# Front end of the layernorm, transpose and V-projection phase: staged weight loads, a fourth input buffer, and a pipelined statistics chain

A Trainium2 kernel in raw Bass for eight cores, reviewed for correctness before it was run.

## The reference

~~~python
import numpy as np
import jax
import jax.numpy as jnp
def _softmax(x, axis=-1):
    return jax.nn.softmax(x, axis=axis)
def _gelu(x):
    return jax.nn.gelu(x, approximate=True)
def _silu(x):
    return jax.nn.silu(x)
def _sigmoid(x):
    return jax.nn.sigmoid(x)
def _layernorm(x, axis=-1, eps=1e-5):
    m = jnp.mean(x, axis=axis, keepdims=True)
    v = jnp.var(x, axis=axis, keepdims=True)
    return (x - m) / jnp.sqrt(v + eps)
def _scatter_add(tgt, idx, src, axis=0):
    return tgt.at[idx].add(src)
def _segment_sum(src, seg, n):
    return jax.ops.segment_sum(src, seg, n)
kernel_name = 'mk_sandwich_d1_jaxref_2048_765626'
def setup_inputs(seed: int = 0):
    np.random.seed(seed)
    _w = jnp.asarray
    def _L0_attn_setup():
        import jax, jax.numpy as jnp
        import numpy as np
        D_MODEL = 2048
        N_HEADS = 16
        HEAD_DIM = D_MODEL // N_HEADS
        B, T = (2, 2048)
        key = jax.random.key(seed)
        ks = jax.random.split(key, 9)
        s = 0.02
        x = jax.random.normal(ks[0], (B, T, D_MODEL), dtype=jnp.float32)
        Wq = jax.random.normal(ks[1], (N_HEADS, D_MODEL, HEAD_DIM), dtype=jnp.float32) * s
        bq = jax.random.normal(ks[2], (N_HEADS, HEAD_DIM), dtype=jnp.float32) * s
        Wk = jax.random.normal(ks[3], (N_HEADS, D_MODEL, HEAD_DIM), dtype=jnp.float32) * s
        bk = jax.random.normal(ks[4], (N_HEADS, HEAD_DIM), dtype=jnp.float32) * s
        Wv = jax.random.normal(ks[5], (N_HEADS, D_MODEL, HEAD_DIM), dtype=jnp.float32) * s
        bv = jax.random.normal(ks[6], (N_HEADS, HEAD_DIM), dtype=jnp.float32) * s
        Wo = jax.random.normal(ks[7], (D_MODEL, D_MODEL), dtype=jnp.float32) * s
        bo = jax.random.normal(ks[8], (D_MODEL,), dtype=jnp.float32) * s
        return {'x': x, 'Wq': Wq, 'bq': bq, 'Wk': Wk, 'bk': bk, 'Wv': Wv, 'bv': bv, 'Wo': Wo, 'bo': bo}
    _L0_attn_in = _L0_attn_setup()
    def _L0_ffn_setup():
        import jax, jax.numpy as jnp
        import numpy as np
        EPS = 1e-07
        def per_token_quant_int8(x, eps=EPS):
            absmax = jnp.max(jnp.abs(x), axis=-1, keepdims=True)
            scale = jnp.maximum(absmax, eps) / 127.0
            q = jnp.clip(jnp.round(x / scale), -128, 127).astype(jnp.int8)
            return (q, scale)
        key = jax.random.key(seed)
        k1, k2, k3, k4 = jax.random.split(key, 4)
        B, S, IN, OUT = (4, 4096, 2048, 2048)
        x = jax.random.normal(k1, (B, S, IN), dtype=jnp.float32)
        weight = jax.random.randint(k2, (OUT, IN), -127, 128, dtype=jnp.int32).astype(jnp.int8)
        w_scale = jax.random.uniform(k3, (OUT, 1), dtype=jnp.float32) * 0.01 + 0.0001
        bias = jax.random.normal(k4, (OUT,), dtype=jnp.float32)
        return {'x': x, 'weight': weight, 'w_scale': w_scale, 'bias': bias}
    _L0_ffn_in = _L0_ffn_setup()
    _d = {
        "L0_attn_x": _L0_attn_in["x"],
        "L0_attn_Wq": _L0_attn_in["Wq"],
        "L0_attn_bq": _L0_attn_in["bq"],
        "L0_attn_Wk": _L0_attn_in["Wk"],
        "L0_attn_bk": _L0_attn_in["bk"],
        "L0_attn_Wv": _L0_attn_in["Wv"],
        "L0_attn_bv": _L0_attn_in["bv"],
        "L0_attn_Wo": _L0_attn_in["Wo"],
        "L0_attn_bo": _L0_attn_in["bo"],
        "L0_ffn_weight": _L0_ffn_in["weight"],
        "L0_ffn_w_scale": _L0_ffn_in["w_scale"],
        "L0_ffn_bias": _L0_ffn_in["bias"],
    }
    _x0 = _d["L0_attn_x"]
    _d["L0_attn_x"] = jax.random.normal(jax.random.fold_in(jax.random.key(seed), 1), (4, 4096, 2048), dtype=_x0.dtype)
    del _x0
    return _d
def reference(L0_attn_x, L0_attn_Wq, L0_attn_bq, L0_attn_Wk, L0_attn_bk, L0_attn_Wv, L0_attn_bv, L0_attn_Wo, L0_attn_bo, L0_ffn_weight, L0_ffn_w_scale, L0_ffn_bias):
    def _L0_attn_ref(x, Wq, bq, Wk, bk, Wv, bv, Wo, bo):
        import jax, jax.numpy as jnp
        import numpy as np
        D_MODEL = 2048
        N_HEADS = 16
        HEAD_DIM = D_MODEL // N_HEADS
        B, T = (2, 2048)
        Bn, Tn, C = x.shape
        H, _, D = Wq.shape
        scale = D ** (-0.5)
        q = jnp.einsum('btc,hcd->bhtd', x, Wq) + bq[None, :, None, :]
        k = jnp.einsum('btc,hcd->bhtd', x, Wk) + bk[None, :, None, :]
        v = jnp.einsum('btc,hcd->bhtd', x, Wv) + bv[None, :, None, :]
        scores = jnp.einsum('bhtd,bhsd->bhts', q, k) * scale
        neg = jnp.finfo(scores.dtype).min
        causal = jnp.triu(jnp.full((Tn, Tn), neg, dtype=scores.dtype), k=1)
        probs = jax.nn.softmax(scores + causal, axis=-1)
        y = jnp.einsum('bhts,bhsd->bhtd', probs, v)
        y = y.transpose(0, 2, 1, 3).reshape(Bn, Tn, H * D)
        return y @ Wo + bo
    def _L0_ffn_ref(x, weight, w_scale, bias):
        import jax, jax.numpy as jnp
        import numpy as np
        EPS = 1e-07
        def per_token_quant_int8(x, eps=EPS):
            absmax = jnp.max(jnp.abs(x), axis=-1, keepdims=True)
            scale = jnp.maximum(absmax, eps) / 127.0
            q = jnp.clip(jnp.round(x / scale), -128, 127).astype(jnp.int8)
            return (q, scale)
        q, in_scale = per_token_quant_int8(x)
        acc = jnp.einsum('bsk,nk->bsn', q, weight, preferred_element_type=jnp.int32)
        out = acc.astype(jnp.float32) * in_scale * w_scale[:, 0] + bias
        return out.astype(jnp.float16)
    x = L0_attn_x
    x = x + _layernorm(_L0_attn_ref(_layernorm(x, axis=-1), L0_attn_Wq, L0_attn_bq, L0_attn_Wk, L0_attn_bk, L0_attn_Wv, L0_attn_bv, L0_attn_Wo, L0_attn_bo), axis=-1)
    x = x + _layernorm(_L0_ffn_ref(_layernorm(x, axis=-1), L0_ffn_weight, L0_ffn_w_scale, L0_ffn_bias), axis=-1)
    return x
~~~

## The kernel before

This version passed the check below.

Parts that the change does not touch are left out, as marked.

~~~python
import contextlib
import numpy as np
import ml_dtypes
import concourse.bass as bass
import concourse.mybir as mybir
from concourse.bass_utils import run_bass_kernel_spmd
F32 = mybir.dt.float32
BF16 = mybir.dt.bfloat16
I8 = mybir.dt.int8
ALU = mybir.AluOpType
AF = mybir.ActivationFunctionType
AX = mybir.AxisListType
LN_EPS = 1e-5
Q_EPS = 1e-7
ROUND = 12582912.0
T, C, H, D = 4096, 2048, 16, 128
NT = T // 128
KC = C // 128
NG = 4
SCALE = float(D) ** -0.5
LAG = 3
END = 10
RP = 16
SB = 10
V2_AT = 10
class Plan:
    def __init__(self, tiles, chunks, queries, jobs, rounds, copies, o_from):
        self.tiles, self.chunks, self.queries, self.jobs = tiles, chunks, queries, jobs
        self.rounds, self.copies = rounds, copies
        self.NK, self.NC = len(tiles), len(queries)
        self.q0 = queries[0][0]
        self.NQ = sum(n for _, n in queries)
        self.NJ = len(jobs)
        self.job_of = {job: j for j, job in enumerate(jobs)}
        self.last_k = max(j for j, (kind, _) in enumerate(jobs) if kind == "k")
        self.keys = []
        for a, n in queries:
            seen = [(s, 0, False) for s in range(self.NK) if tiles[s] < tiles[a]]
            self.keys.append(seen + [(a + i, i, True) for i in range(n)])
        self.steps = [(c, v) + k for c, ks in enumerate(self.keys) for v, k in enumerate(ks)]
        self.N = len(self.steps)
        self.first = [0]
        for ks in self.keys:
            self.first.append(self.first[-1] + len(ks))
        self.groups = [1 if ks[1][1] else 4 for ks in self.keys]
        self.masks = [0]
        for k in self.steps:
# ... lines 48 to 142 left out
    def bounded_before(self, h, j):
# ... lines 144 to 146 left out
        return max(before) if before else None
    def xt(self, t, kc):
        a, n = next((a, n) for a, n in self.chunks if a <= t < a + n)
        return a * 128 * KC + kc * n * 128 + (t - a) * 128
    def frees(self, lo, hi):
        of = [j for j, (kind, c) in enumerate(self.jobs)
              for a, n in [(self.queries if kind == "q" else self.chunks)[c]]
              for x, m in self.chunks if x <= a < x + m
              if x * 128 * KC < hi and (x + m) * 128 * KC > lo]
        return max(of) if of else None
EVEN = [(0, 3), (3, 3), (6, 3), (9, 4), (13, 4), (17, 4)]
PLANS = [
# ... lines 159 to 166 left out
          ("k", 0), ("k", 1), ("k", 2), ("q", 1), ("q", 2)],
         [[7, 6, 5, 4], [3, 0, 1, 2]], False, 46),
]
NKM = max(p.NK for p in PLANS)
NQM = max(p.NQ for p in PLANS)
NCM = max(p.NC for p in PLANS)
KQ = max(p.NK + p.NQ for p in PLANS) * 128
SEMS = (["id_in", "const_in", "cst", "wqk0", "wqk1"]
        + ["wv%d%d" % (s, k) for s in range(2) for k in range(4)] + ["bv%d" % g for g in range(NG)]
        + ["x_in%d" % i for i in range(3)]
        + ["bn_a", "ve_a", "sd_a", "rs_a", "nm_a", "ln_a", "tp_mm", "tp_ev"]
        + ["job_mm", "job_ev"] + ["vs%d" % i for i in range(4)] + ["vl0", "vl1"]
        + ["sq_ok", "misc_mm", "misc_rd", "kr_ok", "km_ok", "bt_ok", "pw_ok", "negb_ok"]
        + ["s_mm", "exp_ok", "mask_ok", "pv_mm", "den_mm", "hi_ok", "lo_ok", "rec_ok", "yc_ok", "y_ev"]
        + ["ys%d" % i for i in range(4)]
        + ["wo%d" % i for i in range(4)] + ["w8%d" % i for i in range(4)]
        + ["cw_in", "cf_in", "bo_in", "bo_a", "bo_ok", "yj0", "yj1", "xc0", "xc1", "xc2", "xc3"]
        + ["o_mm", "bn_o", "bn_c", "bn_l", "ag_a", "ag_c", "mv_c", "ve_c", "sd_c", "rs_c", "nm_c",
           "ln2", "x1_ok", "ln3", "am_ok", "sc_ok", "rc_ok", "qt_ok", "qn_ok", "qx0", "qx1",
           "f_mm", "f_ev", "fb_ok", "ln4", "res_ok", "tl_f", "tl_b", "ln5", "tl_ok",
           "out0", "out1", "out2", "out3", "out_l"])
class Seen:
    def __init__(self, eng, sems):
        self.eng, self.sems, self.top = eng, sems, {}
    def wait_ge(self, name, value):
        if value > self.top.get(name, 0):
            self.top[name] = value
            self.eng.wait_ge(self.sems[name], value)
def build_nc():
# ... lines 196 to 198 left out
    def dram(name, shape, dtype, kind=None):
        return (nc.dram_tensor(name, shape, dtype, kind=kind) if kind else
                nc.dram_tensor(name, shape, dtype)).ap()
    x_seq = dram("x_seq", [T, C], F32, "ExternalInput")
    wq_p = dram("wq_p", [H, 128, C], F32, "ExternalInput")
    wk_p = dram("wk_p", [H, 128, C], F32, "ExternalInput")
    wv_p = dram("wv_p", [NG, 128, KC * 512], F32, "ExternalInput")
    wo_p = dram("wo_p", [4, 128, KC * 512], F32, "ExternalInput")
    w8_p = dram("w8_p", [4, 128, KC * 512], I8, "ExternalInput")
    bqk_cols = dram("bqk_cols", [D, 2 * H], F32, "ExternalInput")
    bv_b = dram("bv_b", [128, C], F32, "ExternalInput")
# ... lines 210 to 217 left out
    with contextlib.ExitStack() as top:
        S = {k: top.enter_context(nc.semaphore(k)) for k in SEMS}
        base = 8448
        area = base + 2 * KC * T
        KB = 1024
        def at(name, shape, dtype, off):
            return nc.alloc_sbuf_tensor_at(name, shape, dtype, offset=off)
        xT = at("xT", [128, KC * T], BF16, base)
        small = area
        tri = at("tri", [128, 128], BF16, small + 256)
        ident = at("ident", [128, 128], BF16, small)
        sel1 = at("sel1", [128, 128], BF16, small + 512)
        ones = at("ones", [128, 128], BF16, small + 768)
        sel2 = at("sel2", [128, 128], BF16, small + 1024)
        sel4 = at("sel4", [128, 128], BF16, small + 1280)
        bqk = at("bqk", [128, 2 * H], F32, small + 1536)
        bn6 = at("bn6", [128, 4, 6], F32, small + 1664)
        mv = at("mv", [128, 2], F32, small + 1760)
        c_ve = at("c_ve", [128, 1], F32, small + 1792)
        c_sd = at("c_sd", [128, 1], F32, small + 1824)
        c_rs = at("c_rs", [128, 4], F32, small + 1856)
        c_nm = at("c_nm", [128, 4], F32, small + 1888)
        kr = at("kr", [128, 2], F32, small + 1920)
        kq4 = at("kq4", [128, 4], F32, small + 1952)
        km1 = at("km1", [128, 1], F32, small + 1984)
        km = at("km", [128, 2], F32, small + 2016)
        qm = at("qm", [128, NCM], F32, small + 2048)
        bt = at("bt", [128, 1], F32, small + 2080)
        pw = at("pw", [128, 1], F32, small + 2112)
        half = at("half", [128, 1], F32, small + 2144)
        negb = at("negb", [128, 2 * NCM], F32, small + 2496)
        d_am = at("d_am", [128, 1], F32, small + 2208)
        r127 = at("r127", [128, 1], F32, small + 2240)
        c127 = at("c127", [128, 1], F32, small + 2272)
        rnd = at("rnd", [128, 1], F32, small + 2304)
        insc = at("insc", [128, NQM], F32, small + 2560)
        d_rc = at("d_rc", [128, 2], F32, small + 2432)
        eps = at("eps", [128, 1], F32, small + 2464)
        A = area + 3 * KB
        wv = [at("wv%d" % s, [128, KC, 512], BF16, A + 16 * KB * s) for s in range(2)]
        xin = at("xin", [128, 3, C], F32, A + 32 * KB)
        xln = at("xln", [128, 2, C], BF16, A + 56 * KB)
        vst = at("vst", [128, 4, 512], BF16, A + 64 * KB)
        bvb = at("bvb", [128, C], F32, A + 68 * KB)
        wqk = [at("wqk0", [128, 2, KC, 128], BF16, A + 76 * KB),
               at("wqk1", [128, 2, KC, 128], BF16, A + 68 * KB)]
        v_sb = [at("v_sb%d" % p, [128, NKM, 128], BF16, A + 8 * KB * p) for p in range(2)]
        kq = [at("kq0", [128, KQ], BF16, A + 32 * KB), at("kq1", [128, KQ], BF16, A + 16 * KB)]
        yT = at("yT", [128, 4, 512], BF16, A + 27 * KB)
        sqk = at("sqk", [128, 4, 512], BF16, A + 43 * KB)
# ... lines 268 to 270 left out
        P = at("P", [128, RP, 512], BF16, A + 50 * KB)
# ... lines 272 to 291 left out
        with nc.psum_tensor("tp", [128, 4, 1024], BF16) as tp:
            pass
        ps = top.enter_context(nc.psum_tensor("ps", [128, 8, 512], F32))
        S_BANK, Y_BANK, DEN, MISC, JOB = 0, 2, 4, 5, 6
        def xt_cols(pl, t0, n, kc):
            o = pl.xt(t0, kc)
            return xT[:, o:o + n * 128]
# ... lines 299 to 307 left out
        def q_cols(pl, h, a, n):
            o = (pl.NK + a - pl.q0) * 128
            return kq[h % 2][:, o:o + n * 128]
        def wo_cols(n, kc):
            o = (7 - n) * KC * 512 + kc * 512
            return xT[:, o:o + 512]
        def w8_cols(n, kc):
            o = (3 - n) * KC * 512 + kc * 512
            return xT[:, o:o + 512]
# ... lines 317 to 325 left out
        def sync_program(sp, pl):
            w = Seen(sp, S)
            NK, NQ, NC, N = pl.NK, pl.NQ, pl.NC, pl.N
            def load_y(j):
                c = next(c for c, (a, m) in enumerate(pl.queries) if j < a - pl.q0 + m)
                if j >= 2:
                    w.wait_ge("o_mm", 4 * (j - 1))
                else:
                    w.wait_ge("s_mm", (H - 1) * N)
# ... lines 335 to 338 left out
            def load_xc(j):
# ... lines 340 to 343 left out
                t = pl.q0 + j
                sp.dma_start(out=x1[j % 4][:, :], in_=x_seq[t * 128:(t + 1) * 128, :]
                             ).then_inc(S["xc%d" % (j % 4)], 16)
            def transpose(j):
                w.wait_ge("qn_ok", j + 1)
                if j >= NQ - 2:
                    w.wait_ge("o_mm", 4 * NQ)
                elif j >= 1:
                    w.wait_ge("f_mm", 4 * j)
                else:
                    w.wait_ge("y_ev", H * NC)
                sp.dma_start_transpose(out=qx(pl, j)[:, :, :], in_=qn[:, :]
                                       ).then_inc(S["qx%d" % (j % 2)], 16)
            def load_x(t):
                if t >= 3:
                    w.wait_ge("ln_a", t - 2)
                sp.dma_start(out=xin[:, t % 3, :], in_=x_seq[t * 128:(t + 1) * 128, :]
                             ).then_inc(S["x_in%d" % (t % 3)], 16)
            def store_v(g, t):
                n = pl.v_no[(g, t)]
                w.wait_ge("job_ev", pl.job_no[("v", g, t)] + 1)
                sp.dma_start(out=v_g[g, t * 128:(t + 1) * 128, :], in_=vst[:, n % 4, :]
                             ).then_inc(S["vs%d" % (n % 4)], 16)
            def load_bv(g):
                sp.dma_start(out=bvb[:, g * 512:(g + 1) * 512], in_=bv_b[:, g * 512:(g + 1) * 512]
                             ).then_inc(S["bv%d" % g], 16)
            load_x(0)
            sp.dma_start(out=ident[:, :], in_=masks_in[:, 0:128]).then_inc(S["id_in"], 16)
            load_x(1)
            load_bv(0)
            load_x(2)
            sp.dma_start(out=tri[:, :], in_=masks_in[:, 128:256]).then_inc(S["const_in"], 16)
            sp.dma_start(out=bqk[:, :], in_=bqk_cols).then_inc(S["const_in"], 16)
            load_x(3)
            for t in range(NK):
                if t + 4 < NK:
                    load_x(t + 4)
                if 4 <= t < 4 + NG - 1:
                    load_bv(t - 3)
                store_v(0, t)
                if t >= V2_AT:
                    store_v(1, t)
            for t in range(V2_AT):
                store_v(1, t)
            for g in range(2, NG):
                for t in range(NK):
                    store_v(g, t)
# ... lines 391 to 393 left out
            for h in range(H):
                if h >= 1 and h + 1 < H:
                    load_v(sp, w, pl, h + 1)
                if h == H - 2:
                    w.wait_ge("job_mm", pl.kq_end[H - 2])
                    sp.dma_start(out=bof[0:1, :], in_=bo_row).then_inc(S["bo_in"], 16)
                    sp.dma_start(out=bof[32:33, :], in_=bo_row).then_inc(S["bo_in"], 16)
                for c, (a, m) in enumerate(pl.queries):
                    n = h * pl.NC + c
                    if h == H - 1 and c == NC - 1:
# ... lines 404 to 460 left out
        def gpsimd_program(g, pl):
            w = Seen(g, S)
            NC, N = pl.NC, pl.N
            def load_wv(grp, k):
                s = grp % 2
                g.dma_start(out=wv[s][:, 4 * k:4 * k + 4, :],
                            in_=wv_p[grp, :, k * 2048:(k + 1) * 2048]
                            ).then_inc(S["wv%d%d" % (s, k)], 16)
            def load_wqk(h):
                p = 0 if h == 0 else (h - 1) % 2
# ... lines 471 to 480 left out
            def bound(h, c):
# ... lines 482 to 484 left out
                if n >= 1:
                    w.wait_ge("pw_ok", n)
                g.tensor_tensor(bt[:, :], qm[:, c:c + 1], km[:, h % 2:h % 2 + 1], ALU.mult
                                ).then_inc(S["bt_ok"], 1)
                w.wait_ge("bt_ok", n + 1)
                if n >= 1:
                    w.wait_ge("negb_ok", n)
                g.tensor_tensor(pw[:, :], bt[:, :], half[:, :], ALU.pow).then_inc(S["pw_ok"], 1)
                w.wait_ge("pw_ok", n + 1)
                if h >= 2:
                    w.wait_ge("exp_ok", (h - 1) * N)
                s = (h % 2) * NC + c
                g.tensor_scalar(negb[:, s:s + 1], pw[:, :], -SCALE, None, ALU.mult
                                ).then_inc(S["negb_ok"], 1)
            bound_order = pl.bound_order
            w.wait_ge("x_in0", 16)
            for k in range(4):
                load_wv(0, k)
            for k in range(4):
                w.wait_ge("ln_a", 1 + 2 * k)
                load_wv(1, k)
            load_wqk(0)
            for grp in range(2, NG):
                w.wait_ge("job_mm", pl.v_end[grp - 2])
                for k in range(4):
                    load_wv(grp, k)
            w.wait_ge("cst", 1)
            for c in bound_order:
                bound(0, c)
            load_wqk(1)
            for h in range(H):
                if h + 2 < H:
                    load_wqk(h + 2)
                if h + 1 == H - 1:
                    for n in range(4):
                        o = (7 - n) * KC * 512
                        j = pl.frees(o, o + KC * 512)
                        if j is not None:
                            w.wait_ge("job_mm", pl.job_no[("kq", H - 1, j)] + 1)
                        for k in range(4):
# ... lines 525 to 551 left out
            for j in range(pl.NQ - 1):
                for n in range(4):
                    part = ffn(pl, j)[:, n * 512:(n + 1) * 512]
                    w.wait_ge("f_ev", 4 * j + n + 1)
                    g.tensor_tensor(part, part, fb[:, n * 512:(n + 1) * 512], ALU.add
                                    ).then_inc(S["fb_ok"], 1)
        def tensor_program(pe, pl):
            w = Seen(pe, S)
            NK, NQ, NJ, NC, N = pl.NK, pl.NQ, pl.NJ, pl.NC, pl.N
            def transposes(t):
                w.wait_ge("ln_a", t + 1)
                for u in (2 * t, 2 * t + 1):
                    if u >= 4:
                        w.wait_ge("tp_ev", u - 3)
                    for k in range(8):
                        kc = (u % 2) * 8 + k
                        mm = pe.transpose(tp[:, u % 4, k * 128:(k + 1) * 128],
                                          xln[:, t % 2, kc * 128:(kc + 1) * 128], ident[:, :])
                    mm.then_inc(S["tp_mm"], 1)
            def open_job(job):
                if job >= 2:
                    w.wait_ge("job_ev", job - 1)
                return JOB + job % 2
            def v_job(grp, t):
                b = open_job(pl.job_no[("v", grp, t)])
                w.wait_ge("tp_ev", 2 * t + 2)
                for kc in range(KC):
                    w.wait_ge("wv%d%d" % (grp % 2, kc // 4), 16 * (grp // 2 + 1))
                    mm = pe.matmul(ps[:, b, :], xt_cols(pl, t, 1, kc), wv[grp % 2][:, kc, :],
                                   start=(kc == 0), stop=(kc == KC - 1))
                mm.then_inc(S["job_mm"], 1)
            def kq_matmul(h, m):
                j, kc = m // 16, m % 16
                kind, c = pl.jobs[j]
                a, n = (pl.queries if kind == "q" else pl.chunks)[c]
                p = 0 if h == 0 else (h - 1) % 2
                job = pl.job_no[("kq", h, j)]
                if kc == 0:
                    open_job(job)
                    w.wait_ge("wqk%d" % p, 32 * ((h + 1) // 2 + 1 if p == 0 else h // 2))
                mm = pe.matmul(ps[:, JOB + job % 2, 0:n * 128],
                               wqk[p][:, 0 if kind == "q" else 1, kc, :],
                               xt_cols(pl, a, n, kc), start=(kc == 0), stop=(kc == 15))
                if kc == 15:
                    mm.then_inc(S["job_mm"], 1)
            def open_misc(*use):
# ... lines 598 to 626 left out
            def values(s):
# ... lines 628 to 635 left out
                if v == 0:
                    w.wait_ge("vl%d" % (h % 2), 16 * (h // 2 + 1))
                    if n >= 2:
                        w.wait_ge("yc_ok" if pl.copies else "y_ev", n - 1)
                pe.matmul(ps[:, Y_BANK + n % 2, q0 * 128:m], v_sb[h % 2][:, kt, :],
                          P[:, s % RP, q0 * 128:m], start=(v == 0),
# ... lines 642 to 663 left out
            def o_matmul(m):
# ... lines 665 to 678 left out
                if k == H:
                    mm.then_inc(S["o_mm"], 1)
            w.wait_ge("id_in", 16)
            transposes(0)
# ... lines 683 to 688 left out
            for t in range(V2_AT):
                v_job(1, t)
            w.wait_ge("cst", 1)
            for j in range(NJ):
                for kc in range(KC):
# ... lines 694 to 721 left out
            for kind, j in tile_order(pl):
                if kind == "o":
# ... lines 724 to 728 left out
                    for n in range(4):
# ... lines 730 to 733 left out
                        for hc in range(H):
                            mm = pe.matmul(ps[:, n, :], yj[:, j % 2, hc, :], wo_cols(n, hc),
                                           start=False, stop=(hc == H - 1))
                        mm.then_inc(S["o_mm"], 1)
                else:
                    w.wait_ge("qx%d" % (j % 2), 16 * (j // 2 + 1))
                    if j == 0:
# ... lines 741 to 745 left out
                    for n in range(4):
                        w.wait_ge("w8%d" % n, 16)
                        if 1 <= j < NQ - 1:
                            w.wait_ge("f_ev", 4 * (j - 1) + n + 1)
                        for kc in range(KC):
                            mm = pe.matmul(ps[:, n if j == NQ - 1 else 4 + n, :],
                                           qx(pl, j)[:, kc, :], w8_cols(n, kc),
                                           start=(kc == 0), stop=(kc == KC - 1))
                        mm.then_inc(S["f_mm"], 1)
        def scalar_program(a, pl):
            w = Seen(a, S)
            NK, NQ, NC, N = pl.NK, pl.NQ, pl.NC, pl.N
            for t in range(NK):
                w.wait_ge("ve_a", t + 1)
                if t >= 1:
                    w.wait_ge("rs_a", t)
                a.activation(c_sd[:, :], c_ve[:, :], AF.Sqrt).then_inc(S["sd_a"], 1)
                w.wait_ge("nm_a", t + 1)
                if t >= 2:
                    w.wait_ge("tp_mm", 2 * (t - 1))
                w.wait_ge("x_in%d" % (t % 3), 16 * (t // 3 + 1))
                a.activation(xln[:, t % 2, :], xin[:, t % 3, :], AF.Identity,
                             bias=c_nm[:, t % 4:t % 4 + 1], scale=c_rs[:, t % 4:t % 4 + 1]
                             ).then_inc(S["ln_a"], 1)
                for u in (2 * t, 2 * t + 1):
                    w.wait_ge("tp_mm", u + 1)
                    a.activation(xt_half(pl, t, u % 2),
                                 tp[:, u % 4, :].rearrange("p (k n) -> p k n", n=128), AF.Copy
                                 ).then_inc(S["tp_ev"], 1)
            def copy_values(h, c):
                n, m = h * NC + c, 128 * pl.queries[c][1]
                w.wait_ge("pv_mm", h * N + pl.first[c + 1])
                if n >= 2:
                    w.wait_ge("y_ev", n - 1)
                a.activation(ysb[n % 2][:, 0:m], ps[:, Y_BANK + n % 2, 0:m], AF.Copy
                             ).then_inc(S["yc_ok"], 1)
            for s in range(H * N):
                h, i = s // N, s % N
                c, v, _, q0, _ = pl.steps[i]
# ... lines 785 to 788 left out
                if s < RP:
                    for r in range(4):
                        w.wait_ge("vs%d" % r, 16 * len(range(r, NG * NK, 4)))
                else:
                    r = s - RP
                    w.wait_ge("pv_mm", r + 1)
                    w.wait_ge("den_mm", (r // N) * pl.NB + pl.batch[r % N] + 1)
                k = (h % 2) * NC + c
                a.activation(P[:, s % RP, q0 * 128:m], ps[:, S_BANK + s % 2, q0 * 128:m],
                             AF.Exp, bias=negb[:, k:k + 1], scale=SCALE).then_inc(S["exp_ok"], 1)
                if pl.copy_due(s):
                    copy_values(*pl.copy_due(s))
            def deviation(i):
                w.wait_ge("ve_c", i + 1)
                if i >= 1:
                    w.wait_ge("rs_c", i)
                a.activation(c_sd[:, :], c_ve[:, :], AF.Sqrt).then_inc(S["sd_c"], 1)
            def quantize(j):
                w.wait_ge("rc_ok", j + 1)
                a.activation(wrk[:, :], wrk[:, :], AF.Identity, bias=rnd[:, :],
                             scale=d_rc[:, j % 2:j % 2 + 1]).then_inc(S["qt_ok"], 1)
            def last_norm(j, i):
                deviation(i)
                w.wait_ge("nm_c", i + 1)
                w.wait_ge("fb_ok", 4 * j + 4)
                a.activation(ffn(pl, j)[:, :], ffn(pl, j)[:, :], AF.Identity,
                             bias=c_nm[:, i % 4:i % 4 + 1],
                             scale=c_rs[:, i % 4:i % 4 + 1]).then_inc(S["ln4"], 1)
            i = 0
            for j in range(NQ + 2):
# ... lines 819 to 823 left out
                if j < NQ:
                    deviation(i)
                    w.wait_ge("nm_c", i + 1)
                    if j >= 1:
                        w.wait_ge("qn_ok", j)
# ... lines 829 to 831 left out
                    a.activation(wrk[:, :], src, AF.Identity, bias=c_nm[:, i % 4:i % 4 + 1],
                                 scale=c_rs[:, i % 4:i % 4 + 1]).then_inc(S["ln2"], 1)
                    if j == 0:
                        for s in range(H * N, H * N + LAG + 1):
# ... lines 836 to 838 left out
                    deviation(i)
                    w.wait_ge("nm_c", i + 1)
                    w.wait_ge("x1_ok", j + 1)
                    a.activation(wrk[:, :], x1[j % 4][:, :], AF.Identity,
                                 bias=c_nm[:, i % 4:i % 4 + 1],
                                 scale=c_rs[:, i % 4:i % 4 + 1]).then_inc(S["ln3"], 1)
                    i += 1
            deviation(i)
            w.wait_ge("nm_c", i + 1)
            for n in range(4):
                w.wait_ge("tl_b", n + 1)
                a.activation(wrk[:, n * 512:(n + 1) * 512], wrk[:, n * 512:(n + 1) * 512],
                             AF.Identity, bias=c_nm[:, i % 4:i % 4 + 1],
                             scale=c_rs[:, i % 4:i % 4 + 1]).then_inc(S["ln5"], 1)
        def vector_program(v, pl):
            w = Seen(v, S)
            NK, NQ, NJ, NC, N = pl.NK, pl.NQ, pl.NJ, pl.NC, pl.N
            v.memset(ones[:, :], 1.0)
            v.memset(sel1[:, :], 0.0)
            v.memset(sel2[:, :], 0.0)
            v.memset(sel4[:, :], 0.0)
            v.memset(half[:, :], 0.5)
            v.memset(rnd[:, :], ROUND)
            v.memset(c127[:, :], 127.0).then_inc(S["bo_a"], 1)
            w.wait_ge("bo_a", 1)
            v.reciprocal(r127[:, :], c127[:, :]).then_inc(S["bo_a"], 1)
            w.wait_ge("bo_a", 2)
            for q in range(4):
                if q < 1:
                    v.memset(sel1[32 * q:32 * q + 1, :], 1.0)
                if q < 2:
                    v.memset(sel2[32 * q:32 * q + 1, :], 1.0)
                last = v.memset(sel4[32 * q:32 * q + 1, :], 1.0)
            last.then_inc(S["cst"], 1)
            stats = {"a": 0, "c": 0}
            def norm_end(parts, i, tag):
                v.bn_aggr(mv[:, :], parts[:, :, :]).then_inc(S["ag_" + tag], 1)
                w.wait_ge("ag_" + tag, i + 1)
                if i >= 1:
                    w.wait_ge("sd_" + tag, i)
                v.tensor_scalar(c_ve[:, :], mv[:, 1:2], LN_EPS, None, ALU.add
                                ).then_inc(S["ve_" + tag], 1)
                w.wait_ge("sd_" + tag, i + 1)
                b = i % 4
                v.reciprocal(c_rs[:, b:b + 1], c_sd[:, :]).then_inc(S["rs_" + tag], 1)
                w.wait_ge("rs_" + tag, i + 1)
                v.tensor_scalar(c_nm[:, b:b + 1], mv[:, 0:1], c_rs[:, b:b + 1], -1.0,
                                ALU.mult, ALU.mult).then_inc(S["nm_" + tag], 1)
            def norm_of(src, i, tag, waits=None):
                for k in range(4):
                    if waits:
                        w.wait_ge(waits[0], waits[1] + k)
                    v.bn_stats(bn6[:, k, :], src[:, k * 512:(k + 1) * 512]
                               ).then_inc(S["bn_" + tag], 1)
                stats[tag] += 4
                w.wait_ge("bn_" + tag, stats[tag])
                norm_end(bn6, i, tag)
            def x_stats(t):
                w.wait_ge("x_in%d" % (t % 3), 16 * (t // 3 + 1))
                if t >= 1:
                    w.wait_ge("nm_a", t)
                if t >= 4:
                    w.wait_ge("ln_a", t - 3)
                norm_of(xin[:, t % 3, :], t, "a")
            def v_out(grp, t):
                n, job = pl.v_no[(grp, t)], pl.job_no[("v", grp, t)]
                w.wait_ge("job_mm", job + 1)
                w.wait_ge("bv%d" % grp, 16)
                if n >= 4:
                    w.wait_ge("vs%d" % (n % 4), 16 * (n // 4))
                v.tensor_tensor(vst[:, n % 4, :], ps[:, JOB + job % 2, :],
                                bvb[:, grp * 512:(grp + 1) * 512], ALU.add
                                ).then_inc(S["job_ev"], 1)
            def kq_out(h, j):
                kind, c = pl.jobs[j]
                a, n = (pl.queries if kind == "q" else pl.chunks)[c]
                job, b = pl.job_no[("kq", h, j)], h if kind == "q" else H + h
                w.wait_ge("job_mm", job + 1)
                if h >= 2 and j == 0:
                    w.wait_ge("s_mm", (h - 1) * N)
                if kind == "q":
                    dst, src = q_cols(pl, h, a, n), sqq[:, 0:n * 128]
                else:
                    dst, src = k_cols(pl, h, a, n), sqk[:, pl.round_at[c][1], 0:n * 128]
                v.tensor_scalar(dst, ps[:, JOB + job % 2, 0:n * 128], bqk[:, b:b + 1], None,
                                ALU.add).then_inc(S["job_ev"], 1)
                w.wait_ge("job_ev", job + 1)
                if pl.bounded_before(h, j):
                    w.wait_ge("misc_mm", pl.misc[("bound",) + pl.bounded_before(h, j)] + 1)
                v.tensor_tensor(src, dst, dst, ALU.mult).then_inc(S["sq_ok"], 1)
            def bound_max(h, j):
                kind, i = pl.bounds[j]
# ... lines 931 to 960 left out
            def mask(s):
# ... lines 962 to 966 left out
                blk = P[:, s % RP, q0 * 128:q0 * 128 + 128]
                v.tensor_tensor(blk, blk, tri[:, :], ALU.mult).then_inc(S["mask_ok"], 1)
            def split_sums(h, c):
                n, r, m = h * NC + c, 32 * pl.groups[c], 128 * pl.queries[c][1]
# ... lines 971 to 977 left out
            def invert(h, c, part):
                n, m = h * NC + c, 128 * pl.queries[c][1]
                use = pl.misc[("comb", h, c)]
                if part == 0:
                    w.wait_ge("misc_mm", use + 1)
                    if n >= 1:
                        w.wait_ge("y_ev", n)
                    v.reciprocal(rb[:, 0:m // 2], ps[:, MISC, 0:m // 2]).then_inc(S["rec_ok"], 1)
                    return
                v.reciprocal(rb[:, m // 2:m], ps[:, MISC, m // 2:m]).then_inc(S["misc_rd"], 1)
                w.wait_ge("rec_ok", n + 1)
                w.wait_ge("misc_rd", use + 1)
                if n >= 4:
                    w.wait_ge("ys%d" % (n % 4), 16 * (n // 4))
                if pl.copies:
                    w.wait_ge("yc_ok", n + 1)
                    v.tensor_tensor(yT[:, n % 4, 0:m], ysb[n % 2][:, 0:m], rb[:, 0:m], ALU.mult
                                    ).then_inc(S["y_ev"], 1)
                    return
                w.wait_ge("pv_mm", h * N + pl.first[c + 1])
                v.tensor_tensor(yT[:, n % 4, 0:m], ps[:, Y_BANK + n % 2, 0:m], rb[:, 0:m], ALU.mult
                                ).then_inc(S["y_ev"], 1)
            def o_out(jj):
                j, n = jj // 4, jj % 4
                job = pl.kq_end[H - 1] + jj
                src = ps[:, JOB + job % 2, :]
                w.wait_ge("o_mm", jj + 1)
                w.wait_ge("bo_ok", 1)
                v.bn_stats(bn_o[j][:, n, :], src).then_inc(S["bn_o"], 1)
                v.tensor_copy(ob[j][:, n * 512:(n + 1) * 512], src).then_inc(S["job_ev"], 1)
            for t in range(3):
                x_stats(t)
            for t in range(NK):
                v_out(0, t)
                if t + 3 < NK:
                    x_stats(t + 3)
                if t >= V2_AT:
                    v_out(1, t)
            w.wait_ge("const_in", 32)
            w.wait_ge("ln_a", NK)
            w.wait_ge("tp_mm", 2 * NK)
            v.memset(hi[:, :], 0.0)
            v.memset(lo[:, :], 0.0)
            for t in range(V2_AT):
                v_out(1, t)
            for j in range(NJ):
                if j - 2 in pl.bounds:
                    bound_max(0, j - 2)
                kq_out(0, j)
            for grp in range(2, NG):
                for t in range(NK):
                    v_out(grp, t)
                    if grp == 2 and t < 2 and NJ - 2 + t in pl.bounds:
                        bound_max(0, NJ - 2 + t)
            for i in range(4):
# ... lines 1033 to 1052 left out
            def quant_scale(j):
# ... lines 1054 to 1057 left out
                v.tensor_scalar(insc[:, j:j + 1], d_am[:, :], Q_EPS, r127[:, :], ALU.max,
                                ALU.mult).then_inc(S["sc_ok"], 1)
                w.wait_ge("sc_ok", j + 1)
                v.reciprocal(d_rc[:, j % 2:j % 2 + 1], insc[:, j:j + 1]).then_inc(S["rc_ok"], 1)
            def quant_out(j):
                w.wait_ge("qt_ok", j + 1)
# ... lines 1064 to 1069 left out
            def f_out(j, n):
# ... lines 1071 to 1075 left out
                v.scalar_tensor_tensor(ffn(pl, j)[:, n * 512:(n + 1) * 512], ps[:, 4 + n, :],
                                       insc[:, j:j + 1], wsc[:, n * 512:(n + 1) * 512],
                                       ALU.mult, ALU.mult).then_inc(S["f_ev"], 1)
            def first_residual(j):
                w.wait_ge("ln2", j + 1)
# ... lines 1081 to 1083 left out
            def second_norm(j, i):
                w.wait_ge("x1_ok", j + 1)
                w.wait_ge("nm_c", i)
                norm_of(x1[j % 4][:, :], i, "c")
            def last_norm(j, i):
                w.wait_ge("nm_c", i)
                norm_of(ffn(pl, j)[:, :], i, "c", ("fb_ok", 4 * j + 1))
            def last_residual(j):
# ... lines 1092 to 1094 left out
            def tail_part(n):
# ... lines 1096 to 1104 left out
                w.wait_ge("tl_b", n + 1)
                v.bn_stats(bn_o[0][:, n, :], part).then_inc(S["bn_l"], 1)
            last = (H - 1, NC - 1)
            w.wait_ge("bn_o", 4)
            norm_end(bn_o[0], 0, "c")
            o_out(4)
# ... lines 1111 to 1124 left out
            w.wait_ge("misc_mm", len(pl.misc))
            w.wait_ge("bn_o", 8)
            norm_end(bn_o[1], 2, "c")
            first_residual(1)
# ... lines 1129 to 1131 left out
            for j in range(2, NQ):
                quant_out(j - 1)
                if j >= 3:
                    last_norm(j - 3, i)
                    last_residual(j - 3)
                    i += 1
                w.wait_ge("nm_c", i)
                norm_of(ps[:, 0:4, :].rearrange("p a b -> p (a b)"), i, "c", ("o_mm", 4 * j + 1))
                f_out(j - 2, 0)
# ... lines 1141 to 1159 left out
            i += 2
            w.wait_ge("bn_l", 4)
            w.wait_ge("nm_c", i)
            norm_end(bn_o[0], i, "c")
            for n in range(4):
# ... lines 1165 to 1205 left out
def make_in_maps(x, Wq, bq, Wk, bk, Wv, bv, Wo, bo, w8, w_scale, fbias):
    bf = ml_dtypes.bfloat16
    B = x.shape[0]
# ... lines 1209 to 1248 left out
_NC_CACHE = {}
def kernel(L0_attn_x, L0_attn_Wq, L0_attn_bq, L0_attn_Wk, L0_attn_bk,
# ... lines 1251 to 1253 left out
    B = x.shape[0]
# ... lines 1255 to 1267 left out
~~~

## The change

The change shortens the opening phase. The first two V weight groups arrive as fp32 over the SP queue into a staging area in the still unused tail of `xT`, and GpSimd casts them to bf16. A fourth `xin` buffer lets input tiles arrive earlier. Statistics are split into `x_begin` and `x_end` with a two-slot `mva`, and epsilon moves into the Sqrt bias, so ScalarE computes one tile's deviation while VectorE works on other tiles. A Sqrt on `eps` warms the activation table, and `V2_AT` moves to 14 to match when the second weight group arrives.

~~~diff
--- before.py
+++ after.py
@@ -21,9 +21,9 @@
 LAG = 3
 END = 10
 RP = 16
 SB = 10
-V2_AT = 10
+V2_AT = 14
 class Plan:
     def __init__(self, tiles, chunks, queries, jobs, rounds, copies, o_from):
         self.tiles, self.chunks, self.queries, self.jobs = tiles, chunks, queries, jobs
         self.rounds, self.copies = rounds, copies
@@ -172,17 +172,17 @@
 NCM = max(p.NC for p in PLANS)
 KQ = max(p.NK + p.NQ for p in PLANS) * 128
 SEMS = (["id_in", "const_in", "cst", "wqk0", "wqk1"]
         + ["wv%d%d" % (s, k) for s in range(2) for k in range(4)] + ["bv%d" % g for g in range(NG)]
-        + ["x_in%d" % i for i in range(3)]
-        + ["bn_a", "ve_a", "sd_a", "rs_a", "nm_a", "ln_a", "tp_mm", "tp_ev"]
+        + ["x_in%d" % i for i in range(4)] + ["ws%d" % i for i in range(4)] + ["wc"]
+        + ["bn_a", "sd_a", "rs_a", "nm_a", "ln_a", "tp_mm", "tp_ev"]
         + ["job_mm", "job_ev"] + ["vs%d" % i for i in range(4)] + ["vl0", "vl1"]
         + ["sq_ok", "misc_mm", "misc_rd", "kr_ok", "km_ok", "bt_ok", "pw_ok", "negb_ok"]
         + ["s_mm", "exp_ok", "mask_ok", "pv_mm", "den_mm", "hi_ok", "lo_ok", "rec_ok", "yc_ok", "y_ev"]
         + ["ys%d" % i for i in range(4)]
         + ["wo%d" % i for i in range(4)] + ["w8%d" % i for i in range(4)]
         + ["cw_in", "cf_in", "bo_in", "bo_a", "bo_ok", "yj0", "yj1", "xc0", "xc1", "xc2", "xc3"]
-        + ["o_mm", "bn_o", "bn_c", "bn_l", "ag_a", "ag_c", "mv_c", "ve_c", "sd_c", "rs_c", "nm_c",
+        + ["o_mm", "bn_o", "bn_c", "bn_l", "ag_a", "ag_c", "sd_c", "rs_c", "nm_c",
            "ln2", "x1_ok", "ln3", "am_ok", "sc_ok", "rc_ok", "qt_ok", "qn_ok", "qx0", "qx1",
            "f_mm", "f_ev", "fb_ok", "ln4", "res_ok", "tl_f", "tl_b", "ln5", "tl_ok",
            "out0", "out1", "out2", "out3", "out_l"])
 class Seen:
@@ -232,9 +232,8 @@
         sel4 = at("sel4", [128, 128], BF16, small + 1280)
         bqk = at("bqk", [128, 2 * H], F32, small + 1536)
         bn6 = at("bn6", [128, 4, 6], F32, small + 1664)
         mv = at("mv", [128, 2], F32, small + 1760)
-        c_ve = at("c_ve", [128, 1], F32, small + 1792)
         c_sd = at("c_sd", [128, 1], F32, small + 1824)
         c_rs = at("c_rs", [128, 4], F32, small + 1856)
         c_nm = at("c_nm", [128, 4], F32, small + 1888)
         kr = at("kr", [128, 2], F32, small + 1920)
@@ -254,9 +253,11 @@
         d_rc = at("d_rc", [128, 2], F32, small + 2432)
         eps = at("eps", [128, 1], F32, small + 2464)
         A = area + 3 * KB
         wv = [at("wv%d" % s, [128, KC, 512], BF16, A + 16 * KB * s) for s in range(2)]
-        xin = at("xin", [128, 3, C], F32, A + 32 * KB)
+        xin = [at("xin%d" % i, [128, C], F32, A + o * KB) for i, o in enumerate((32, 40, 48, 76))]
+        stage = at("stage", [128, 4, 4 * 512], F32, base + 24 * KC * 128 * 2)
+        mva = at("mva", [128, 2, 2], F32, small + 2880)
         xln = at("xln", [128, 2, C], BF16, A + 56 * KB)
         vst = at("vst", [128, 4, 512], BF16, A + 64 * KB)
         bvb = at("bvb", [128, C], F32, A + 68 * KB)
         wqk = [at("wqk0", [128, 2, KC, 128], BF16, A + 76 * KB),
@@ -354,12 +355,17 @@
                     w.wait_ge("y_ev", H * NC)
                 sp.dma_start_transpose(out=qx(pl, j)[:, :, :], in_=qn[:, :]
                                        ).then_inc(S["qx%d" % (j % 2)], 16)
             def load_x(t):
-                if t >= 3:
-                    w.wait_ge("ln_a", t - 2)
-                sp.dma_start(out=xin[:, t % 3, :], in_=x_seq[t * 128:(t + 1) * 128, :]
-                             ).then_inc(S["x_in%d" % (t % 3)], 16)
+                if t >= 4:
+                    w.wait_ge("ln_a", t - 3)
+                sp.dma_start(out=xin[t % 4][:, :], in_=x_seq[t * 128:(t + 1) * 128, :]
+                             ).then_inc(S["x_in%d" % (t % 4)], 16)
+            def load_wv(grp, k):
+                if grp == 1:
+                    w.wait_ge("wc", k + 1)
+                sp.dma_start(out=stage[:, k, :], in_=wv_p[grp, :, k * 2048:(k + 1) * 2048]
+                             ).then_inc(S["ws%d" % k], 16)
             def store_v(g, t):
                 n = pl.v_no[(g, t)]
                 w.wait_ge("job_ev", pl.job_no[("v", g, t)] + 1)
                 sp.dma_start(out=v_g[g, t * 128:(t + 1) * 128, :], in_=vst[:, n % 4, :]
@@ -368,17 +374,23 @@
                 sp.dma_start(out=bvb[:, g * 512:(g + 1) * 512], in_=bv_b[:, g * 512:(g + 1) * 512]
                              ).then_inc(S["bv%d" % g], 16)
             load_x(0)
             sp.dma_start(out=ident[:, :], in_=masks_in[:, 0:128]).then_inc(S["id_in"], 16)
+            load_wv(0, 0)
+            load_wv(0, 1)
             load_x(1)
+            load_wv(0, 2)
+            load_wv(0, 3)
+            load_x(2)
             load_bv(0)
-            load_x(2)
             sp.dma_start(out=tri[:, :], in_=masks_in[:, 128:256]).then_inc(S["const_in"], 16)
             sp.dma_start(out=bqk[:, :], in_=bqk_cols).then_inc(S["const_in"], 16)
             load_x(3)
             for t in range(NK):
                 if t + 4 < NK:
                     load_x(t + 4)
+                if t in (5, 7, 9, 11):
+                    load_wv(1, (t - 5) // 2)
                 if 4 <= t < 4 + NG - 1:
                     load_bv(t - 3)
                 store_v(0, t)
                 if t >= V2_AT:
@@ -496,14 +508,15 @@
                 s = (h % 2) * NC + c
                 g.tensor_scalar(negb[:, s:s + 1], pw[:, :], -SCALE, None, ALU.mult
                                 ).then_inc(S["negb_ok"], 1)
             bound_order = pl.bound_order
-            w.wait_ge("x_in0", 16)
-            for k in range(4):
-                load_wv(0, k)
-            for k in range(4):
-                w.wait_ge("ln_a", 1 + 2 * k)
-                load_wv(1, k)
+            for grp in range(2):
+                for k in range(4):
+                    w.wait_ge("ws%d" % k, 16 * (grp + 1))
+                    g.tensor_copy(wv[grp][:, 4 * k:4 * k + 4, :],
+                                  stage[:, k, :].rearrange("p (k n) -> p k n", n=512)
+                                  ).then_inc(S["wc"], 1)
+            w.wait_ge("ln_a", pl.NK)
             load_wqk(0)
             for grp in range(2, NG):
                 w.wait_ge("job_mm", pl.v_end[grp - 2])
                 for k in range(4):
@@ -575,9 +588,12 @@
             def v_job(grp, t):
                 b = open_job(pl.job_no[("v", grp, t)])
                 w.wait_ge("tp_ev", 2 * t + 2)
                 for kc in range(KC):
-                    w.wait_ge("wv%d%d" % (grp % 2, kc // 4), 16 * (grp // 2 + 1))
+                    if grp < 2:
+                        w.wait_ge("wc", 4 * grp + kc // 4 + 1)
+                    else:
+                        w.wait_ge("wv%d%d" % (grp % 2, kc // 4), 16)
                     mm = pe.matmul(ps[:, b, :], xt_cols(pl, t, 1, kc), wv[grp % 2][:, kc, :],
                                    start=(kc == 0), stop=(kc == KC - 1))
                 mm.then_inc(S["job_mm"], 1)
             def kq_matmul(h, m):
@@ -754,25 +770,40 @@
                         mm.then_inc(S["f_mm"], 1)
         def scalar_program(a, pl):
             w = Seen(a, S)
             NK, NQ, NC, N = pl.NK, pl.NQ, pl.NC, pl.N
-            for t in range(NK):
-                w.wait_ge("ve_a", t + 1)
+            def deviation_a(t):
+                w.wait_ge("ag_a", t + 1)
                 if t >= 1:
                     w.wait_ge("rs_a", t)
-                a.activation(c_sd[:, :], c_ve[:, :], AF.Sqrt).then_inc(S["sd_a"], 1)
+                a.activation(c_sd[:, :], mva[:, t % 2, 1:2], AF.Sqrt, bias=eps[:, :]
+                             ).then_inc(S["sd_a"], 1)
+            def normalize(t):
                 w.wait_ge("nm_a", t + 1)
                 if t >= 2:
                     w.wait_ge("tp_mm", 2 * (t - 1))
-                w.wait_ge("x_in%d" % (t % 3), 16 * (t // 3 + 1))
-                a.activation(xln[:, t % 2, :], xin[:, t % 3, :], AF.Identity,
+                w.wait_ge("x_in%d" % (t % 4), 16 * (t // 4 + 1))
+                a.activation(xln[:, t % 2, :], xin[t % 4][:, :], AF.Identity,
                              bias=c_nm[:, t % 4:t % 4 + 1], scale=c_rs[:, t % 4:t % 4 + 1]
                              ).then_inc(S["ln_a"], 1)
+            w.wait_ge("cst", 1)
+            a.activation(c_sd[:, :], eps[:, :], AF.Sqrt)
+            deviation_a(0)
+            normalize(0)
+            for t in range(NK):
+                if t == 24:
+                    w.wait_ge("wc", 8)
                 for u in (2 * t, 2 * t + 1):
                     w.wait_ge("tp_mm", u + 1)
                     a.activation(xt_half(pl, t, u % 2),
                                  tp[:, u % 4, :].rearrange("p (k n) -> p k n", n=128), AF.Copy
                                  ).then_inc(S["tp_ev"], 1)
+                if t < 2:
+                    deviation_a(t + 1)
+                if t + 1 < NK:
+                    normalize(t + 1)
+                if 1 <= t < NK - 2:
+                    deviation_a(t + 2)
             def copy_values(h, c):
                 n, m = h * NC + c, 128 * pl.queries[c][1]
                 w.wait_ge("pv_mm", h * N + pl.first[c + 1])
                 if n >= 2:
@@ -798,12 +829,12 @@
                              AF.Exp, bias=negb[:, k:k + 1], scale=SCALE).then_inc(S["exp_ok"], 1)
                 if pl.copy_due(s):
                     copy_values(*pl.copy_due(s))
             def deviation(i):
-                w.wait_ge("ve_c", i + 1)
+                w.wait_ge("ag_c", i + 1)
                 if i >= 1:
                     w.wait_ge("rs_c", i)
-                a.activation(c_sd[:, :], c_ve[:, :], AF.Sqrt).then_inc(S["sd_c"], 1)
+                a.activation(c_sd[:, :], mv[:, 1:2], AF.Sqrt, bias=eps[:, :]).then_inc(S["sd_c"], 1)
             def quantize(j):
                 w.wait_ge("rc_ok", j + 1)
                 a.activation(wrk[:, :], wrk[:, :], AF.Identity, bias=rnd[:, :],
                              scale=d_rc[:, j % 2:j % 2 + 1]).then_inc(S["qt_ok"], 1)
@@ -858,8 +889,9 @@
             v.memset(sel2[:, :], 0.0)
             v.memset(sel4[:, :], 0.0)
             v.memset(half[:, :], 0.5)
             v.memset(rnd[:, :], ROUND)
+            v.memset(eps[:, :], LN_EPS)
             v.memset(c127[:, :], 127.0).then_inc(S["bo_a"], 1)
             w.wait_ge("bo_a", 1)
             v.reciprocal(r127[:, :], c127[:, :]).then_inc(S["bo_a"], 1)
             w.wait_ge("bo_a", 2)
@@ -869,16 +901,13 @@
                 if q < 2:
                     v.memset(sel2[32 * q:32 * q + 1, :], 1.0)
                 last = v.memset(sel4[32 * q:32 * q + 1, :], 1.0)
             last.then_inc(S["cst"], 1)
-            stats = {"a": 0, "c": 0}
+            stats = {"c": 0}
             def norm_end(parts, i, tag):
-                v.bn_aggr(mv[:, :], parts[:, :, :]).then_inc(S["ag_" + tag], 1)
-                w.wait_ge("ag_" + tag, i + 1)
                 if i >= 1:
                     w.wait_ge("sd_" + tag, i)
-                v.tensor_scalar(c_ve[:, :], mv[:, 1:2], LN_EPS, None, ALU.add
-                                ).then_inc(S["ve_" + tag], 1)
+                v.bn_aggr(mv[:, :], parts[:, :, :]).then_inc(S["ag_" + tag], 1)
                 w.wait_ge("sd_" + tag, i + 1)
                 b = i % 4
                 v.reciprocal(c_rs[:, b:b + 1], c_sd[:, :]).then_inc(S["rs_" + tag], 1)
                 w.wait_ge("rs_" + tag, i + 1)
@@ -892,15 +921,29 @@
                                ).then_inc(S["bn_" + tag], 1)
                 stats[tag] += 4
                 w.wait_ge("bn_" + tag, stats[tag])
                 norm_end(bn6, i, tag)
-            def x_stats(t):
-                w.wait_ge("x_in%d" % (t % 3), 16 * (t // 3 + 1))
+            def x_begin(t):
+                w.wait_ge("x_in%d" % (t % 4), 16 * (t // 4 + 1))
                 if t >= 1:
-                    w.wait_ge("nm_a", t)
+                    w.wait_ge("ag_a", t)
+                if t >= 2:
+                    w.wait_ge("nm_a", t - 1)
+                    w.wait_ge("sd_a", t - 1)
+                for k in range(4):
+                    v.bn_stats(bn6[:, k, :], xin[t % 4][:, k * 512:(k + 1) * 512]
+                               ).then_inc(S["bn_a"], 1)
+                w.wait_ge("bn_a", 4 * t + 4)
+                v.bn_aggr(mva[:, t % 2, :], bn6[:, :, :]).then_inc(S["ag_a"], 1)
+            def x_end(t):
+                b = t % 4
+                w.wait_ge("sd_a", t + 1)
                 if t >= 4:
                     w.wait_ge("ln_a", t - 3)
-                norm_of(xin[:, t % 3, :], t, "a")
+                v.reciprocal(c_rs[:, b:b + 1], c_sd[:, :]).then_inc(S["rs_a"], 1)
+                w.wait_ge("rs_a", t + 1)
+                v.tensor_scalar(c_nm[:, b:b + 1], mva[:, t % 2, 0:1], c_rs[:, b:b + 1], -1.0,
+                                ALU.mult, ALU.mult).then_inc(S["nm_a"], 1)
             def v_out(grp, t):
                 n, job = pl.v_no[(grp, t)], pl.job_no[("v", grp, t)]
                 w.wait_ge("job_mm", job + 1)
                 w.wait_ge("bv%d" % grp, 16)
@@ -1004,14 +1047,18 @@
                 w.wait_ge("o_mm", jj + 1)
                 w.wait_ge("bo_ok", 1)
                 v.bn_stats(bn_o[j][:, n, :], src).then_inc(S["bn_o"], 1)
                 v.tensor_copy(ob[j][:, n * 512:(n + 1) * 512], src).then_inc(S["job_ev"], 1)
-            for t in range(3):
-                x_stats(t)
+            for t in range(2):
+                x_begin(t)
+                x_end(t)
+            x_begin(2)
             for t in range(NK):
                 v_out(0, t)
+                if t + 2 < NK:
+                    x_end(t + 2)
                 if t + 3 < NK:
-                    x_stats(t + 3)
+                    x_begin(t + 3)
                 if t >= V2_AT:
                     v_out(1, t)
             w.wait_ge("const_in", 32)
             w.wait_ge("ln_a", NK)
~~~

## The check

The check is the build for the chip, then a run in the instruction-level simulator with its race detector on. The run must end, and the outputs must be finite and agree with the reference within bounds. The ways it can end:

A. it passes
B. a data race: two accesses to the same memory (SBUF, PSUM or DRAM) that nothing orders, a PSUM bank conflict among them
C. a semaphore race: a wait that different increments can meet, or an increment or clear that is not ordered with a wait and can change what the wait sees
D. deadlock or hang: instructions wait on each other for ever, whether the build finds the cycle, the simulator stops, or the run times out
E. NaN or inf turns up in an output or on the way
F. wrong values: finite, but they differ from the reference by more than the check allows
G. a read of memory that was never written or still holds another tile's data, or an access out of bounds
H. the build refuses the kernel: no space, an operand or instruction that the hardware rules do not allow, or a check of the builder such as low-precision accumulation
I. the chip stops the program with an error

## The review, before the run

**Staging area against `xT`.** `stage` starts at `base + 24 * KC * 128 * 2` and is 32 KiB, so it covers tiles 24 to 31 of `xT`.
- `EVEN` ends at tile 20, so that plan never writes there in this phase.
- The other plan names eight key chunks, and a chunk holds at most four tiles. Covering 32 tiles forces eight chunks of four, so one starts exactly at tile 24. No earlier tile's kc-major write spills past 24.
- ScalarE has `if t == 24: w.wait_ge("wc", 8)` before its first write there.
- The later `wo`/`w8` loads come from GpSimd after its `v_end[1]` wait. That wait implies `wc` reached 8, even where `frees` returns None.

**Stage reuse.** `load_wv(1, k)` waits `wc >= k+1`, the end of the copy that read slot k. `ws%d` goes to 16, then 32, never with two DMAs in flight. `v_job` waits `wc` 1..4 for group 0 and 5..8 for group 1. Groups 2 and 3 are now the first users of `wv%d%d`, so 16 is right.

**DMA dtype.** `wv_p` and `stage` are both F32, so the SP DMA does not cast. The GpSimd copy casts SBUF to SBUF.

**`xin[3]` and `wqk0`.** Both sit at A+76 KB. `load_wqk(0)` now follows `w.wait_ge("ln_a", pl.NK)`. That covers every normalize and, through `nm_a`, every `bn_stats`. `load_x(t)` waits `ln_a >= t-3`, which is tile t-4 in the same slot.

**Statistics chain.**
- `bn6` reuse waits `ag_a >= t`.
- Reuse of `mva[t%2]` waits `nm_a` and `sd_a >= t-1`, which covers both readers of tile t-2.
- `c_sd` reuse waits `rs_a >= t`.
- `c_rs` and `c_nm` reuse waits `ln_a >= t-3`.
- In phase c, `bn_aggr` into `mv` now follows `sd_c >= i`, so the Sqrt that reads `mv` directly is finished. The existing `nm_c` waits cover VectorE's own reads.

**Deadlock walk.** ScalarE issues d0, n0; at t=0 d1, n1; at t=1 d2, n2, d3; then n(t+1), d(t+2). This covers 0..NK-1 exactly once. VectorE's `v_out(0,t)` needs transposes(t+1), hence n(t+1), whose `x_end(t+1)` ran one iteration earlier. `x_end(t+2)` needs d(t+2), whose `x_begin(t+2)` also ran one iteration earlier. `v_job(1,14)` needs `wc` 8, whose last load SP issues at t=11 with no store later than `store_v(0,10)` ahead of it. No cycle appears.

**Order and slots.** `V2_AT=14` is below 21 and 32. SP and VectorE use the constant alike, and `job_no` is assumed to do the same in the hidden `Plan` lines.

**Space and initialisation.** `mva` at small+2880 takes 16 bytes and ends inside the 3 KiB block. `insc` ends near 2644. A hidden neighbour there cannot be fully excluded. `eps` is set before the `cst` increment, and ScalarE waits `cst`.

**Numerics.** sqrt(var + eps) through the bias is the same formula, and the weights are still rounded to bf16 once.

**Least trusted place.** The warm-up `a.activation(c_sd[:, :], eps[:, :], AF.Sqrt)` carries no increment, and `deviation_a(0)` then writes `c_sd` waiting only on `ag_a`, which VectorE raises on its own. Two ScalarE writes to the same bytes are therefore ordered by program order alone.

Elsewhere the kernel guards even same-engine write-after-read, for example `y_ev` before `rb` and `negb_ok` before `pw`. A strict detector could object here. In its favour, ScalarE is a strict FIFO and both writes go through one pipe. The code also already relies on a later increment covering earlier work, as with `last.then_inc(S["cst"], 1)`. VectorE reads `c_sd` only after `sd_a`, raised by the second write. An ordered write-after-write is probably accepted.

A 55%, B 30%, C 2%, D 4%, E 1%, F 3%, G 2%, H 3%, I 0%.

Forecast: A

## The result

The version failed with a data race.

~~~text
RaceCondition: Single-core race (core 0)
WRITE(c_sd_53) without proper synchronization with prior op WRITE(c_sd_53) which is Activation instruction #1, but this WRITE is only synchronized with Activation instructions through #0.
Prior Instruction I-30177 : ACT Activation out=[dt.float32@c_sd_53_set:[[1, 128], [1, 1]]] in=[dt.float32@eps_71_set:[[1, 128], [1, 1]], 0, 1, 0] func=ActivationFunctionType.Sqrt 
Current Instruction I-30179 : ACT Activation out=[dt.float32@c_sd_53_set:[[1, 128], [1, 1]]] in=[dt.float32@mva_79_set+1:[[4, 128], [1, 1]], dt.float32@eps_71_set:[[1, 128], [1, 1]], 1, 0] func=ActivationFunctionType.Sqrt  update:S[sd_a]++1
~~~

## The repair

A later version passed the same check. Against the failing version:

~~~diff
--- before.py
+++ after.py
@@ -251,18 +251,19 @@
         rnd = at("rnd", [128, 1], F32, small + 2304)
         insc = at("insc", [128, NQM], F32, small + 2560)
         d_rc = at("d_rc", [128, 2], F32, small + 2432)
         eps = at("eps", [128, 1], F32, small + 2464)
         A = area + 3 * KB
         wv = [at("wv%d" % s, [128, KC, 512], BF16, A + 16 * KB * s) for s in range(2)]
         xin = [at("xin%d" % i, [128, C], F32, A + o * KB) for i, o in enumerate((32, 40, 48, 76))]
         stage = at("stage", [128, 4, 4 * 512], F32, base + 24 * KC * 128 * 2)
         mva = at("mva", [128, 2, 2], F32, small + 2880)
+        warm = at("warm", [128, 1], F32, small + 2912)
         xln = at("xln", [128, 2, C], BF16, A + 56 * KB)
         vst = at("vst", [128, 4, 512], BF16, A + 64 * KB)
         bvb = at("bvb", [128, C], F32, A + 68 * KB)
         wqk = [at("wqk0", [128, 2, KC, 128], BF16, A + 76 * KB),
                at("wqk1", [128, 2, KC, 128], BF16, A + 68 * KB)]
         v_sb = [at("v_sb%d" % p, [128, NKM, 128], BF16, A + 8 * KB * p) for p in range(2)]
         kq = [at("kq0", [128, KQ], BF16, A + 32 * KB), at("kq1", [128, KQ], BF16, A + 16 * KB)]
         yT = at("yT", [128, 4, 512], BF16, A + 27 * KB)
         sqk = at("sqk", [128, 4, 512], BF16, A + 43 * KB)
@@ -780,19 +781,19 @@
             def normalize(t):
                 w.wait_ge("nm_a", t + 1)
                 if t >= 2:
                     w.wait_ge("tp_mm", 2 * (t - 1))
                 w.wait_ge("x_in%d" % (t % 4), 16 * (t // 4 + 1))
                 a.activation(xln[:, t % 2, :], xin[t % 4][:, :], AF.Identity,
                              bias=c_nm[:, t % 4:t % 4 + 1], scale=c_rs[:, t % 4:t % 4 + 1]
                              ).then_inc(S["ln_a"], 1)
             w.wait_ge("cst", 1)
-            a.activation(c_sd[:, :], eps[:, :], AF.Sqrt)
+            a.activation(warm[:, :], eps[:, :], AF.Sqrt)
             deviation_a(0)
             normalize(0)
             for t in range(NK):
                 if t == 24:
                     w.wait_ge("wc", 8)
                 for u in (2 * t, 2 * t + 1):
                     w.wait_ge("tp_mm", u + 1)
                     a.activation(xt_half(pl, t, u % 2),
                                  tp[:, u % 4, :].rearrange("p (k n) -> p k n", n=128), AF.Copy
~~~

## Which parts matter

Each of these was run through the same check:

- only the part of the repair at lines 260 to 260 (from `xln = at("xln", [128, 2, C], BF16, A + 56 * KB)`) of the failing version: failed with a data race, as before

## Why

The race is between the first two activations in `scalar_program`. The new warm-up line is `a.activation(c_sd[:, :], eps[:, :], AF.Sqrt)`. It writes `c_sd` and carries no `then_inc`. The next call, `deviation_a(0)`, writes the same `c_sd` with `bias=eps[:, :]` and increments `sd_a`. Both instructions appear in the tool's message: the prior one reads only `eps` and updates nothing, and the current one reads `mva` at offset 1 and updates `sd_a`.

The order of events is as follows.

1. ScalarE passes `w.wait_ge("cst", 1)` and issues the warm-up Sqrt, which is "Activation instruction #1" in the message.
2. `deviation_a(0)` waits for `w.wait_ge("ag_a", t + 1)`, that is, 1. VectorE raises `ag_a` in `x_begin(0)`, which waits on `x_in0` and on its own `bn_a`. Nothing in that chain depends on ScalarE.
3. The other wait, `w.wait_ge("rs_a", t)`, stands under `if t >= 1:` and is skipped at t = 0.
4. The second Sqrt therefore writes `c_sd` with no wait that implies the first has completed. The message says this directly: it "is only synchronized with Activation instructions through #0", while the earlier write is #1.

For later tiles the guard is sound. `deviation_a(t)` waits `rs_a >= t`, VectorE raises `rs_a` from the reciprocal that reads `c_sd`, and that reciprocal itself waits on `sd_a`. The t = 0 exemption holds only while `deviation_a(0)` is the first writer of `c_sd`. The warm-up made it the second.

Program order on ScalarE does not satisfy the detector. It looked for a semaphore chain that comes back to ScalarE, and none covers the warm-up before the second Sqrt writes.

The repair has two parts. The line `warm = at("warm", [128, 1], F32, small + 2912)` gives the warm-up its own bytes, and `a.activation(warm[:, :], eps[:, :], AF.Sqrt)` writes there. In the printed code nothing else reads or writes `warm`, so the two Sqrts no longer share an output and no order between them is needed. This removes the conflict itself and does not hide it from the checker.

The run with the allocation part alone failed with a data race as before. The operative part is thus the changed destination. The allocation only makes that name available, and the redirect without it was not run.

The rest of the change was kept in the version that passed: the staging area, the fourth `xin` buffer, the two-slot `mva`, the Sqrt bias and `V2_AT`. None of it needed alteration.

A `then_inc` on the warm-up, with a ScalarE wait on it before `deviation_a(0)`, should also order the two writes; dropping the warm-up should remove the conflict. Neither was run. The evidence does not settle whether the warm-up saves any time.

## On a chip

Probably only the checker objects: both writes come from ScalarE, whose queue the Trainium skill's "PSUM — Partial Sum Buffer" calls strict FIFO, and VectorE reads `c_sd` only after the second write raises `sd_a`. No measurement shown covers two unsynchronised ScalarE writes to the same bytes. If the warm-up's write did land after the second write and before VectorE's reciprocal read `c_sd`, tile 0 would be scaled by about 1/sqrt(1e-5), roughly 316, in place of the reciprocal of its own deviation.

## The review in hindsight

The review named the exact pair of writes as its least trusted place and said that program order alone orders them, yet it forecast A and gave B 30%. The step that went wrong is "An ordered write-after-write is probably accepted." It assumed that the detector credits ScalarE's program order.

The precedent it leaned on, `last.then_inc(S["cst"], 1)`, does not support that. There a later increment covers earlier work for whoever waits on it. Here no ScalarE wait before the second write covers the warm-up.

The code held better precedents. On VectorE, `sel1` and `sel2` are each cleared by one memset and partly rewritten by later ones, and `w.wait_ge("bo_a", 1)` and `w.wait_ge("bo_a", 2)` stand in between. The `c_sd` writes of consecutive tiles are separated by `w.wait_ge("rs_a", t)`.

The review's line "`c_sd` reuse waits `rs_a >= t`." holds from t = 1 on; its least trusted place then took up t = 0, where the wait is skipped and the warm-up has already been issued. The remaining walk, over staging, buffers and deadlock, agrees with the repaired version passing.

## What to carry to other kernels

When a warm-up or dummy instruction is added, give it an output that nothing else touches, or order it with a semaphore like any other write. Program order on one engine did not satisfy this race detector for two writes to the same bytes. A guard such as `if t >= 1:` says that trip 0 is the first user of the buffer, so check it again whenever new code runs before the loop and touches that buffer.
